# Transformer block with linear attention and top-4 routed neuron feed-forward

A Trainium2 kernel in raw Bass, and a series of changes to it. Each change is traced through the code, then its result is given.

The kernel works on 19 tiles of 119 rows, and a front loop pipelined over all engines computes layer norms, attention with exp and relu features, and the logits from which four neurons are picked per row for each of two products. For each product, `rank` and `slots` give every pick a slot in blocks of 64 rows per neuron, and `tables` builds the slot-to-row table in `PB[1]` as a sum of products of `HOT_LO`, from the Scalar engine, and `HOT_HI`, from the Vector engine, which carries the row number. `experts` gathers rows through that table with Pool DMAs, transposes them, multiplies each block by the weights that `ETAB` selects and stores the results, which are then gathered back and combined with the routing weights. Most working buffers have two parts chosen by the tile's parity j. Named semaphores, counted per tile and carried on from the first table to the second by `q * NT`, order the engines.

## The inputs

The reference program's inputs, by name, type and shape:

~~~text
x: float32 [128, 3, 64, 64]
cls_tok: float32 [1, 1, 192]
L0_tok_W: float32 [192, 768]
L0_tok_b: float32 [192]
L0_tok_pos: float32 [1, 16, 192]
L0_attn_w_qkv: float32 [576, 192]
L0_attn_w_proj: float32 [192, 192]
L0_attn_b_proj: float32 [192]
L0_ffn_f_know: float32 [128, 192, 128]
L0_ffn_r_know: float32 [128, 128, 192]
L0_ffn_W_fk: float32 [192, 64]
L0_ffn_b_fk: float32 [64]
L0_ffn_W_rk: float32 [192, 64]
L0_ffn_b_rk: float32 [64]
L0_ffn_emb_fk: float32 [128, 64]
L0_ffn_emb_rk: float32 [128, 64]
~~~

## The kernel

This version passes the check below. Parts that the changes do not touch are left out, as marked.

~~~python
import concourse.bass as bass
from concourse import mybir
from contextlib import ExitStack
B, NPOS, D = 128, 17, 192
IMGS = 7
P = IMGS * NPOS
NT = -(-B // IMGS)
KC = 6
HC = D // 2
NH, DH = 12, 16
NN, R, DS, K = 128, 128, 64, 4
BS = 64
NBLK = -(-(NT * P * K // BS + NN) // 8) * 8
ITS = NBLK // 8
ROWS = NBLK * BS
HI = ROWS // 128
MAXB = -(-NT * P // BS)
PARTS = NT - 3
FCOLS = NN * R // PARTS
CI, CM, CO, CU, CE, CB, CT, CP, CN, CG = 0, 128, 247, 375, 503, 505, 505 + NBLK, 505 + NBLK + MAXB, 506 + NBLK + MAXB, 634 + NBLK + MAXB
CR = CG + 96
NC = CR + NT
MAGIC = 1.5 * 2 ** 23
def constants(np):
    c = np.zeros((128, NC), np.float32)
    p = np.arange(128)
    c[:, CI:CI + 128] = np.eye(128)
    c[:, CM:CM + P] = (p[:, None] // NPOS) == (np.arange(P)[None] // NPOS)
    c[:, CO:CO + 128] = p[None]
    c[:, CU:CU + 128] = p[:, None] < p[None]
    c[:, CE] = (p // DH) % 2 == 0
    c[:, CE + 1] = (p // DH) % 2 == 1
    c[:, CB:CB + NBLK] = np.arange(NBLK)[None]
    c[:, CT:CT + MAXB] = BS * np.arange(MAXB)[None]
    c[:, CP] = ROWS + p
    c[:, CN:CN + 128] = p[:, None] <= p[None]
    c[:, CG:CG + 96] = (p[:, None] // DH) == (np.arange(96)[None] // DH)
    c[:, CR:CR + NT] = np.arange(NT)[None] * P + p[:, None]
    return c
def vit_block(nc, xt_d, wt_d, bias_d, wqkv_d, wproj_d, bproj_d, wmid_d, bmid_d, emb_d, f_d, r_d, const_d, out_d):
    f32, bf16, i32, u32 = mybir.dt.float32, mybir.dt.bfloat16, mybir.dt.int32, mybir.dt.uint32
    ALU, ACT, AX = mybir.AluOpType, mybir.ActivationFunctionType, mybir.AxisListType
    ds = bass.ds
    ctx = ExitStack()
    with ctx:
        def sb(name, shape, dt=f32):
            return ctx.enter_context(nc.sbuf_tensor(name, shape, dt))
        def ps(name):
            return ctx.enter_context(nc.psum_tensor(name, [128, 512], f32))
        def sem(name):
            return ctx.enter_context(nc.semaphore(name))
        x2_d = nc.dram_tensor("x2", [NT * P, D], f32, kind="Internal").ap()
        ys_d = nc.dram_tensor("ys", [ROWS, R], f32, kind="Internal").ap()
        h_d = nc.dram_tensor("h", [NT * P, R], f32, kind="Internal").ap()
        zs_d = nc.dram_tensor("zs", [ROWS, D], f32, kind="Internal").ap()
        W = sb("W", [128, NN * 2 * R])
        CST = sb("CST", [128, NC])
        H = sb("H", [P, NT, D])
        X2W = sb("X2W", [128, NT * D])
        X2 = X2W[0:P].rearrange("p (t d) -> p t d", d=D)
        XBT = X2W[:, 0:2048].rearrange("p (g c) -> p g c", g=4)
        M = sb("M", [P, NT, 2 * NN], bf16)
        MPRE = sb("MPRE", [P, NT + 1, 2 * NN], bf16)
        XBW = sb("XBW", [128, 8 * D])
        XB = XBW[:].rearrange("p (g a d) -> p g a d", g=4, a=2)
        HOT_HI = XBW[0:P, 0:8 * HI].rearrange("p (j k n) -> p j k n", j=2, k=K)
        TOPA = sb("TOPA", [P, NT, 2, K])
        IDXF = sb("IDXF", [P, NT, 2 * K])
        ZS = sb("ZS", [P, NT, 2])
        WTS = sb("WTS", [P, NT, 2, K])
        WSUM = sb("WSUM", [P, NT, 2])
        SLOT = sb("SLOT", [P, 2, NT, K])
        LOHI = sb("LOHI", [P, 2, 2, K])
        IDST = sb("IDST", [128, 2, K], i32)
        IDG = sb("IDG", [128, 4, 2], i32)
        TAB = sb("TAB", [128, 2, HI], i32)
        HSTG = sb("HSTG", [P, 2, R])
        G = sb("G", [128, 2, K, D])
        YB = [t[0:BS].rearrange("p (b d) -> p b d", d=D) for t in (G[:].rearrange("p j k d -> p (j k d)"), X2W[:, 2048:2048 + 8 * D])]
        JUNK = sb("JUNK", [P, K, NN], bf16)
        HOT_LO = [t[0:P, 0:2 * K * NN].rearrange("p (j k n) -> p j k n", j=2, k=K) for t in (G[:].rearrange("p j k d -> p (j k d)"), X2W)]
        SQ = sb("SQ", [P, K, NN])
        NB = sb("NB", [128, 2], bf16)
        NBF = sb("NBF", [128, 2])
        NBR = sb("NBR", [128, 2, 128], bf16)
        END = sb("END", [128, 2])
        GE = sb("GE", [128, 2, NBLK], bf16)
        ETF = sb("ETF", [1, 2, NBLK])
        ETAB = sb("ETAB", [1, 2, NBLK], i32)
        UB = sb("UB", [128, 128], bf16)
        UIB = sb("UIB", [128, 128], bf16)
        ONES = sb("ONES", [128, 128], bf16)
        THR = sb("THR", [128, MAXB])
        TICK = sb("TICK", [128, 5])
        used = [NN * R]
        def front(parts, shape, dt=f32):
            n = 1
# ... lines 98 to 109 left out
        XT = front(128, [2, KC, P])
        WT = front(128, [KC, D])
        WQKV = front(HC, [2, 3 * D])
        WPROJ = front(HC, [2, D])
        WMID = front(HC, [2, 2 * DS])
        BMID = front(128, [2])
        EMB = front(128, [2 * DS])
        ESQ = front(128, [2 * DS])
        ENS = front(128, [6, 2])
        EBD = front(128, [2 * NN])
        BIASE = front(P, [2, D])
        BPROJ = front(P, [D])
        LNC = front(P, [4])
        Y = front(P, [2, D])
        X2P = front(P, [2, D])
        YT = front(HC, [2, 2, P])
        QK = front(HC, [2, 4, P])
        Q = front(HC, [2, 2, 2, P])
        EX = front(HC, [4, P])
        RX = front(HC, [4, P])
        V32 = front(P, [2, NH, 2 * DH])
        KS = front(HC, [2, IMGS])
        QKS = front(HC, [2, P])
        SM = front(P, [3, 2, 2, P])
        RD = front(HC, [2, P])
        OT = front(HC, [2, 2, P])
        X2T = front(HC, [2, 2, P])
        MID = front(128, [2, P])
        L = front(P, [2, 2 * NN])
        EJ = front(P, [2, NN])
        ST = front(P, [2, 6])
        MV = front(P, [4, 2])
        RS = front(P, [4, 6])
        TOPP = front(P, [2, 2, 8])
        IDXP = front(P, [2, 2, 8], u32)
        IDXS = front(P, [2, 2 * K])
        NM = front(P, [2, 2])
        MP = front(P, [2, NN], bf16)
        ID = CST[:, CI:CI + 128]
        IMASK = CST[0:P, CM:CM + P]
        IOTA = CST[0:P, CO:CO + NN]
        PB = [ps(f"PB{i}") for i in range(8)]
        PE_PROJ, PE_E = PB[0][0:P, 0:D], PB[1][0:P, 0:D]
        PE_YT = PB[3][0:HC, 0:2 * P].rearrange("p (c t) -> p c t", c=2)
        PE_X2T = PB[3][0:HC, 2 * P:4 * P].rearrange("p (c t) -> p c t", c=2)
        PE_QK = PB[2][0:HC, 0:4 * P].rearrange("p (c t) -> p c t", c=4)
        PE_S = [PB[3 + r][0:P, 0:4 * P].rearrange("p (c e t) -> p c e t", c=2, e=2) for r in range(3)]
        PE_V = PB[6][0:P, 0:D]
        PE_O = PB[6][0:HC, 0:2 * P].rearrange("p (c t) -> p c t", c=2)
        PE_DEN = PB[0][0:HC, D:D + 2 * P].rearrange("p (c t) -> p c t", c=2)
        PE_L, PE_MID = PB[7][0:P, 0:2 * NN], PB[7][:, 2 * NN:2 * NN + P]
        names = """met1 met3 metf metr loaded consts_in misc_set eb_sq eb_sum eb_sqrt eb_n1 eb_n2 eb_n3 eb_n4 eb_n5 eb_norm eb_T eb_ready
            x_in0 x_in1 emb_done emb_evac st1 stats1 rs1a rs1b rs1c rs1d rs1e rs1f rstd1 y_ready yT_done yT_evac qk_done act_qk qk_ready
            v_done v_ready s_done s_masked o_done o_rec oT_ready den_done qmask_ready ks_ready qks_ready pick0 pick1 hb_ready proj_done h2_ready st2 stats2
            rs2a rs2b rs2c rs2d rs2e rs2f rstd2 x2_ready x2_kept x2T_done x2T_evac mid_done mid_evac log_done log_evac max_done idx_done
            topk_done idx_kept negmax z_done m_ready mpre_ready
            f_in f_in_upper r_in x2_stored cnt_done nb_cmp nb_ready nbr_ready base_done end_ready ge_ready etab_done etf_ready etab_ready
            w1 w2 w3 w4 w5 w6 weights_ready
            rank_done slot_ready sc1 sc2 sc3 hi_ready lohi_ready lo_sq hot_lo hot_hi hot_used tab_done tab_ready
            gidx_ready gath0 gath1 comb1 comb2 comb3 hstg_ready h_stored0 h_stored1
            g2idx_ready g2a0 g2a1 comb21 comb22 comb23 comb24 out_ready out_stored""".split()
        S = {n: sem(n) for n in names}
        class Stage:
            def __init__(self, n):
                self.idx_ready = sem(f"{n}_idx_ready")
                self.rows_in = [sem(f"{n}_rows_in{i}") for i in range(4)]
                self.rows_T, self.rows_T_evac = sem(f"{n}_rows_T"), sem(f"{n}_rows_T_evac")
                self.mm_done, self.mm_evac = sem(f"{n}_mm_done"), sem(f"{n}_mm_evac")
                self.stored = [sem(f"{n}_stored{i}") for i in range(2)]
        FEAT, REST = Stage("feat"), Stage("rest")
        block = ctx.enter_context(nc.Block())
        def need(eng, s, val):
            if not isinstance(val, int) or val > 0:
                eng.wait_ge(S[s] if isinstance(s, str) else s, val)
        def apart(eng):
            eng.wait_ge(S["consts_in"], 16)
        def tile_loop(eng, body, first, last, head, tail):
            assert (last + 1 - tail - first - head) % 2 == 0 and (first + head) % 2 == 0
            for i in range(first, first + head):
                body(i, i % 2)
            with eng.Fori(0, (last + 1 - tail - first - head) // 2) as u:
                body(u * 2 + (first + head), 0)
                body(u * 2 + (first + head + 1), 1)
            for i in range(last + 1 - tail, last + 1):
                body(i, i % 2)
        def front_loop(eng, body):
            tile_loop(eng, body, 0, NT + 4, 6, 6)
        def on(i, s):
            return not isinstance(i, int) or 0 <= i - s < NT
        def pair_sem(i, j):
            return 8 * (i - j) + 16
        @block.sync
        def _(sp):
            sp.dma_start(CST[:], const_d).then_inc(S["consts_in"], 16)
            for dst, src in ((WT, wt_d), (BIASE, bias_d), (WQKV, wqkv_d), (EMB, emb_d),
                             (BMID[:, 0:1], bmid_d), (WPROJ, wproj_d), (BPROJ, bproj_d), (WMID, wmid_d)):
                sp.dma_start(dst, src).then_inc(S["loaded"], 16)
            def load_x(i, j):
                need(sp, "emb_done", i - 1)
                sp.dma_start(XT[:, j], xt_d[ds(i, 1)].rearrange("a p c t -> (a p) c t")).then_inc(S[f"x_in{j}"], 16)
                if not isinstance(i, int):
                    part = i - 2
                    sp.dma_start(W[0:HC, ds(part * FCOLS, FCOLS)], f_d[:, ds(part * FCOLS, FCOLS)]).then_inc(S["f_in"], 16)
            tile_loop(sp, load_x, 0, NT - 1, 2, 1)
            sp.wait_ge(S["x2_kept"], NT)
            sp.dma_start(x2_d.rearrange("(t p) d -> p t d", p=P), X2).then_inc(S["x2_stored"], 16)
            sp.wait_ge(S["m_ready"], 2 * NT)
            sp.wait_ge(S["z_done"], NT)
            sp.wait_ge(S["x2_kept"], NT)
            sp.wait_ge(S["idx_kept"], NT)
            sp.wait_ge(S["negmax"], NT)
            for q in (2, 3):
                sp.dma_start(W[0:HC, q * 8192:(q + 1) * 8192], f_d[:, q * 8192:(q + 1) * 8192]).then_inc(S["f_in_upper"], 16)
            def experts(st, dst, n):
                def step(i, j):
                    need(sp, st.mm_evac, 2 * i + 2)
                    sp.dma_start(dst[ds(i * 8 * BS, 8 * BS)].rearrange("(b p) d -> p b d", p=BS),
                                 YB[j][:, :, 0:n]).then_inc(st.stored[j], 16)
                tile_loop(sp, step, 0, ITS - 1, 2, 2)
            experts(FEAT, ys_d, R)
            sp.wait_ge(FEAT.mm_done, 2 * ITS)
            for q in range(4):
                sp.dma_start(W[:, q * 6144:(q + 1) * 6144], r_d[:, q * 6144:(q + 1) * 6144]).then_inc(S["r_in"], 16)
            def store_h(i, j):
                need(sp, "hstg_ready", i + 1)
                sp.dma_start(h_d[ds(i * P, P)], HSTG[:, j]).then_inc(S[f"h_stored{j}"], 16)
            tile_loop(sp, store_h, 0, NT - 1, 2, 1)
            experts(REST, zs_d, D)
            def store(i, j):
                need(sp, "out_ready", i + 1)
                sp.dma_start(out_d[ds(i, 1)].rearrange("a t d -> (a t) d"),
                             H[:, ds(i, 1)].rearrange("p a d -> p (a d)")).then_inc(S["out_stored"], 16)
            tile_loop(sp, store, 0, NT - 1, 2, 1)
            sp.wait_ge(S["out_stored"], 16 * NT)
        @block.tensor
        def _(pe):
# ... lines 246 to 248 left out
            pe.wait_ge(S["eb_norm"], 1)
            tr(PB[7][:, 0:128], ESQ, ID).then_inc(S["eb_T"], 1)
            def step(i, j):
                a, b, c, d, e, ja, jb, jc, jd, je = i - 1, i - 2, i - 3, i - 4, i - 5, 1 - j, j, 1 - j, j, 1 - j
# ... lines 253 to 311 left out
                if on(i, 4):
                    need(pe, "mid_evac", d + 1)
                    if isinstance(d, int) and d == 0:
                        pe.wait_ge(S["eb_ready"], 1)
                    mm(PE_L, MID[:, jd], EBD, start=True, stop=True).then_inc(S["log_done"], 1)
                if on(i, 2):
                    need(pe, "v_ready", a + 1 if on(i, 1) else b + 1)
# ... lines 319 to 328 left out
            pe.wait_ge(S["mpre_ready"], NT)
            pe.wait_ge(S["misc_set"], 1)
            for q in range(2):
                last = mm(PB[0][:, q:q + 1], MPRE[:, NT, q * NN:(q + 1) * NN], ONES[0:P, 0:1], start=True, stop=True)
            last.then_inc(S["cnt_done"], 1)
            pe.wait_ge(S["nbr_ready"], 1)
            mm(PB[0][:, 2:4], UIB[:], NB[:], start=True, stop=True).then_inc(S["base_done"], 1)
            pe.wait_ge(S["ge_ready"], 1)
            for q in range(2):
                last = mm(PB[6 + q][0:1, 0:NBLK], ONES[:, 0:1], GE[:, q], start=True, stop=True)
            last.then_inc(S["etab_done"], 1)
            def rank(q, i, j):
                need(pe, "slot_ready", i - 1 + q * NT)
                o = PB[2 + j][0:P, 0:NN]
                mm(o, NBR[:, q, 0:P], UB[:], start=True, stop=False)
                mm(o, UB[0:P, 0:P], M[:, ds(i, 1), q * NN:(q + 1) * NN].rearrange("p a n -> p (a n)"), start=False, stop=False)
                mm(o, ONES[0:P, 0:P], MPRE[:, ds(i, 1), q * NN:(q + 1) * NN].rearrange("p a n -> p (a n)"),
                   start=False, stop=True).then_inc(S["rank_done"], 1)
            def table(q, i, j):
                need(pe, "hot_lo", i + 1 + q * NT)
                need(pe, "hot_hi", i + 1 + q * NT)
                for k in range(K):
                    last = mm(PB[1][:, 0:HI], HOT_LO[q][:, j, k], HOT_HI[:, j, k], start=isinstance(i, int) and i + k == 0,
                              stop=isinstance(i, int) and i == NT - 1 and k == K - 1)
                last.then_inc(S["hot_used"], 1)
            def tables(q):
                rank(q, 0, 0)
                rank(q, 1, 1)
                def step(i, j):
                    table(q, i, j)
                    if not isinstance(i, int) or i + 2 < NT:
                        rank(q, i + 2, j)
                tile_loop(pe, step, 0, NT - 1, 2, 3)
            tables(0)
            def experts(st, q, na, m, n, wcol):
                def turn(i, j, h):
                    need(pe, st.rows_in[2 * j + h], 16 * (i - j) + 32)
                    need(pe, st.rows_T_evac, 2 * i + h - 3)
                    for a in range(2):
                        for cc in range(na):
                            t = a * na + cc
                            last = tr(PB[2 * j + h][0:m, t * 128:(t + 1) * 128], XB[:, 2 * j + h, a, cc * m:(cc + 1) * m], ID)
                    last.then_inc(st.rows_T, 1)
                def product(i, j, h):
                    _, e = nc.values_load_multi_w_load_instructions(ETAB[0:1, q, ds(i * 8 + 4 * h, 4)], engines=[mybir.EngineType.PE],
                                                                    min_val=0, max_val=(NN - 1) * wcol,
                                                                    skip_runtime_bounds_check_because="ETAB is clamped to the last neuron")
                    need(pe, st.rows_T_evac, 2 * i + h + 1)
                    need(pe, st.mm_evac, 2 * i + h - 1)
                    for b in range(4):
                        o = PB[4 + 2 * h + b // 2][0:BS, (b % 2) * n:(b % 2) * n + n]
                        for cc in range(na):
                            col = ((b // 2) * na + cc) * 128 + (b % 2) * BS
                            last = mm(o, XBT[0:m, 2 * j + h, col:col + BS], W[0:m, ds(e[b] + cc * n, n)], start=(cc == 0), stop=(cc == na - 1))
                    last.then_inc(st.mm_done, 1)
                turn(0, 0, 0)
                def step(i, j):
                    turn(i, j, 1)
                    product(i, j, 0)
                    if not isinstance(i, int) or i + 1 < ITS:
                        turn(i + 1, 1 - j, 0)
                    product(i, j, 1)
                tile_loop(pe, step, 0, ITS - 1, 2, 2)
            pe.wait_ge(S["etab_ready"], 1)
            pe.wait_ge(S["f_in"], 16 * PARTS)
            pe.wait_ge(S["f_in_upper"], 32)
            experts(FEAT, 0, 2, HC, R, 2 * R)
            tables(1)
            pe.wait_ge(S["r_in"], 64)
            experts(REST, 1, 1, 128, D, D)
        @block.scalar
        def _(act):
            A = nc.scalar.activation
# ... lines 402 to 405 left out
            def step(i, j):
                a, b, c, d, e, ja, jb, jc, jd, je = i - 1, i - 2, i - 3, i - 4, i - 5, 1 - j, j, 1 - j, j, 1 - j
                if on(i, 1):
                    need(act, "yT_done", a + 1)
                    need(act, "v_done", a - 1)
                    nc.scalar.copy(YT[:, ja], PE_YT).then_inc(S["yT_evac"], 1)
                if on(i, 5):
                    need(act, "negmax", e + 1)
                    need(act, "z_done", e)
                    for q in range(2):
                        last = A(EJ[:, q], L[:, je, q * NN:(q + 1) * NN], ACT.Exp, bias=NM[:, je, q:q + 1],
                                 accum_out=ZS[:, ds(e, 1), q:q + 1].rearrange("p a q -> p (a q)"))
                    last.then_inc(S["z_done"], 1)
                if on(i, 1):
                    need(act, "qk_done", a + 1)
                    need(act, "qk_ready", a)
                    A(EX, PE_QK, ACT.Exp)
                    A(RX, PE_QK, ACT.Relu).then_inc(S["act_qk"], 1)
                    need(act, "v_done", a + 1)
                    need(act, "o_done", a - 1)
                    if isinstance(a, int) and a == 0:
                        act.wait_ge(S["misc_set"], 1)
                    v32 = V32[:, ja].rearrange("p (h e) d -> p h e d", e=2)
                    v = PE_V.rearrange("p (h e d) -> p h e d", e=2, d=DH)
                    nc.scalar.copy(v32[:, :, 0, 0:DH], v[:, :, 0])
                    nc.scalar.copy(v32[:, :, 1, DH:2 * DH], v[:, :, 1]).then_inc(S["v_ready"], 1)
                if on(i, 4):
                    need(act, "x2T_done", d + 1)
                    need(act, "mid_done", d - 1)
                    nc.scalar.copy(X2T[:, jd], PE_X2T).then_inc(S["x2T_evac"], 1)
                if on(i, 1):
                    need(act, "qk_ready", a + 1)
                    need(act, "s_done", 3 * (a - 1))
                    for odd in range(2):
                        last = A(Q[:, ja, :, odd], QK[:, ja, 0:2], ACT.Copy, scale=CST[0:HC, CE + odd:CE + odd + 1])
                    last.then_inc(S["qmask_ready"], 1)
                if on(i, 4):
                    need(act, "mid_done", d + 1)
                    need(act, "log_done", d - 1)
                    A(MID[:, jd], PE_MID, ACT.Identity, bias=BMID[:, 0:1]).then_inc(S["mid_evac"], 1)
                    need(act, "log_done", d + 1)
                    need(act, "idx_done", d - 1)
                    nc.scalar.copy(L[:, jd], PE_L).then_inc(S["log_evac"], 1)
            front_loop(act, step)
            def tables(q):
                def step(i, j):
                    need(act, "lohi_ready", i + 1 + q * NT)
                    need(act, "hot_lo", i + q * NT)
                    for k in range(K):
                        last = A(SQ[:, k], IOTA, ACT.Square, bias=LOHI[:, j, 1, k:k + 1])
                    last.then_inc(S["lo_sq"], 1)
                    need(act, "lo_sq", i + 1 + q * NT)
                    need(act, "hot_used", i - 1 + q * NT)
                    A(HOT_LO[q][:, j], SQ[:], ACT.Relu, scale=-1.0, bias=1.0).then_inc(S["hot_lo"], 1)
                tile_loop(act, step, 0, NT - 1, 2, 3)
            tables(0)
            act.wait_ge(S["w1"], 1)
            A(WTS[:], WTS[:], ACT.Exp).then_inc(S["w2"], 1)
            def experts(st, q, m, w):
                def stage(i, j, h):
                    nc.scalar.copy(IDG[:, 2 * j + h], TAB[:, q, ds(i * 4 + 2 * h, 2)]).then_inc(st.idx_ready, 1)
                act.wait_ge(S["tab_ready"], q + 1)
                for g in range(4):
                    stage(g // 2, g // 2, g % 2)
                def step(i, j):
                    for h in range(2):
                        need(act, st.rows_T, 2 * i + h + 1)
                        if not isinstance(i, int) or i + 2 < ITS:
                            stage(i + 2, j, h)
                        need(act, st.mm_done, 2 * i + h - 3)
                        nc.scalar.copy(XBT[0:m, 2 * j + h, 0:w], PB[2 * j + h][0:m, 0:w]).then_inc(st.rows_T_evac, 1)
                tile_loop(act, step, 0, ITS - 1, 2, 2)
            experts(FEAT, 0, HC, 512)
# ... lines 479 to 481 left out
        def _(dve):
            V = nc.vector
# ... lines 484 to 498 left out
            V.tensor_tensor(BIASE[:, 0], BIASE[:, 0], BIASE[:, 1], ALU.add).then_inc(S["misc_set"], 1)
            V.tensor_tensor(ESQ, EMB, EMB, ALU.mult).then_inc(S["eb_sq"], 1)
            dve.wait_ge(S["eb_sq"], 1)
            V.tensor_reduce(ENS[:, 0], ESQ.rearrange("p (q d) -> p q d", q=2), axis=AX.X, op=ALU.add).then_inc(S["eb_sum"], 1)
# ... lines 503 to 506 left out
            dve.wait_ge(S["eb_n2"], 1)
            V.tensor_tensor(ENS[:, 3], ENS[:, 3], ENS[:, 0], ALU.mult).then_inc(S["eb_n3"], 1)
            dve.wait_ge(S["eb_n3"], 1)
            V.tensor_tensor(ENS[:, 3], ENS[:, 3], ENS[:, 1], ALU.add).then_inc(S["eb_n4"], 1)
            dve.wait_ge(S["eb_n4"], 1)
            V.tensor_scalar(ENS[:, 4], ENS[:, 3], 0.5, 1e-8, ALU.mult, ALU.add).then_inc(S["eb_n5"], 1)
            dve.wait_ge(S["eb_n5"], 1)
            V.reciprocal(ENS[:, 5], ENS[:, 4]).then_inc(S["eb_n5"], 1)
            dve.wait_ge(S["eb_n5"], 2)
            V.tensor_tensor(ESQ.rearrange("p (q d) -> p q d", q=2), EMB.rearrange("p (q d) -> p q d", q=2),
                            ENS[:, 5].rearrange("p (q o) -> p q o", o=1).broadcast_to([128, 2, DS]), ALU.mult).then_inc(S["eb_norm"], 1)
            dve.wait_ge(S["eb_T"], 1)
            V.tensor_copy(EBD[0:DS, 0:NN], PB[7][0:DS, 0:NN])
            V.tensor_copy(EBD[DS:128, NN:2 * NN], PB[7][DS:128, 0:NN]).then_inc(S["eb_ready"], 1)
            dve.wait_ge(S["misc_set"], 1)
            def row(buf, t):
                return buf[:, ds(t, 1)].rearrange("p a d -> p (a d)")
            def pick(e, je, k):
                for q in range(2):
                    m, at = MP[:, q], IDXS[:, je, q * K + k:q * K + k + 1]
                    if k == 0:
                        need(dve, "m_ready", 2 * e)
                        V.tensor_scalar(m, IOTA, at, None, ALU.is_equal).then_inc(S[f"pick{q}"], 1)
                    else:
                        need(dve, f"pick{q}", e * (K - 1) + k)
                        V.scalar_tensor_tensor(row(M, e)[:, q * NN:(q + 1) * NN] if k == K - 1 else m, IOTA, at, m,
                                               ALU.is_equal, ALU.add).then_inc(S[f"pick{q}" if k < K - 1 else "m_ready"], 1)
            def step(i, j):
                a, b, c, d, e, ja, jb, jc, jd, je = i - 1, i - 2, i - 3, i - 4, i - 5, 1 - j, j, 1 - j, j, 1 - j
                if on(i, 1):
                    need(dve, "rstd1", a + 1)
                    need(dve, "yT_done", a - 1)
                    V.tensor_scalar(Y[:, ja], row(H, a), MV[:, ja, 0:1], RS[:, ja, 5:6], ALU.subtract, ALU.mult).then_inc(S["y_ready"], 1)
                if on(i, 4):
                    need(dve, "rstd2", d + 1)
# ... lines 542 to 582 left out
                if on(i, 1):
                    need(dve, "act_qk", a + 1)
                    need(dve, "s_done", 3 * (a - 1))
                    V.scalar_tensor_tensor(QK[:, ja], EX, 1.0, RX, ALU.min, ALU.add).then_inc(S["qk_ready"], 1)
                if on(i, 5):
                    need(dve, "topk_done", e + 1)
# ... lines 589 to 597 left out
                if on(i, 1):
                    need(dve, "ks_ready", a + 1)
                    need(dve, "den_done", a)
                    V.tensor_tensor(QKS.rearrange("p c (m t) -> p (c m) t", m=IMGS), QK[:, ja, 0:2].rearrange("p c (m t) -> p (c m) t", m=IMGS),
                                    KS.rearrange("p c (m o) -> p (c m) o", o=1).broadcast_to([HC, 2 * IMGS, NPOS]),
                                    ALU.mult).then_inc(S["qks_ready"], 1)
                if on(i, 0):
                    apart(dve)
# ... lines 606 to 615 left out
                def mask(r):
                    need(dve, "s_done", 3 * b + r + 1)
                    V.tensor_tensor(SM[:, r].rearrange("p c e t -> p (c e) t"), PE_S[r].rearrange("p c e t -> p (c e) t"),
                                    IMASK.rearrange("p (o t) -> p o t", o=1).broadcast_to([P, 4, P]), ALU.mult).then_inc(S["s_masked"], 1)
                if on(i, 2):
                    need(dve, "o_done", b)
# ... lines 622 to 625 left out
                if on(i, 2):
# ... lines 627 to 629 left out
                    need(dve, "proj_done", b - 1)
                    V.tensor_tensor(OT[:, jb], PE_O, RD, ALU.mult).then_inc(S["oT_ready"], 1)
            front_loop(dve, step)
            dve.wait_ge(S["cnt_done"], 1)
            for q in range(2):
                V.tensor_scalar(THR[:], CST[:, CT:CT + MAXB], PB[0][:, q:q + 1], 0.0, ALU.is_lt, ALU.add,
                                accum_out=NBF[:, q:q + 1]).then_inc(S["nb_cmp"], 1)
                dve.wait_ge(S["nb_cmp"], q + 1)
            V.tensor_copy(NB[:], NBF[:]).then_inc(S["nb_ready"], 1)
            for q in range(2):
                last = V.tensor_scalar(NBR[:, q], ONES[:], NBF[:, q:q + 1], float(BS), ALU.mult, ALU.mult)
            last.then_inc(S["nbr_ready"], 1)
            dve.wait_ge(S["base_done"], 1)
            V.tensor_copy(END[:], PB[0][:, 2:4]).then_inc(S["end_ready"], 1)
            dve.wait_ge(S["end_ready"], 1)
            for q in range(2):
                last = V.tensor_scalar(GE[:, q], CST[:, CB:CB + NBLK], END[:, q:q + 1], None, ALU.is_ge)
            last.then_inc(S["ge_ready"], 1)
            def slots(q, i, j):
                need(dve, "rank_done", i + 1 + q * NT)
                for k in range(K):
                    last = V.scalar_tensor_tensor(JUNK[:, k], IOTA, IDXF[:, ds(i, 1), q * K + k:q * K + k + 1].rearrange("p a k -> p (a k)"),
                                                  PB[2 + j][0:P, 0:NN], ALU.is_equal, ALU.mult,
                                                  accum_out=SLOT[:, q, ds(i, 1), k:k + 1].rearrange("p a k -> p (a k)"))
                last.then_inc(S["slot_ready"], 1)
            def split(q, i, j):
                n = i + 1 + q * NT
                at = SLOT[:, q, ds(i, 1)].rearrange("p a k -> p (a k)")
                hi, lo = LOHI[:, j, 0], LOHI[:, j, 1]
                need(dve, "slot_ready", n)
                need(dve, "lo_sq", n - 2)
                V.tensor_scalar(hi, at, 1 / 128, -63.5 / 128, ALU.mult, ALU.add).then_inc(S["sc1"], 1)
                need(dve, "sc1", n)
                V.tensor_scalar(hi, hi, MAGIC, None, ALU.add).then_inc(S["sc2"], 1)
                need(dve, "sc2", n)
                V.tensor_scalar(hi, hi, MAGIC, None, ALU.subtract).then_inc(S["hi_ready"], 1)
                need(dve, "hi_ready", n)
                V.scalar_tensor_tensor(lo, hi, 128.0, at, ALU.mult, ALU.subtract).then_inc(S["lohi_ready"], 1)
            def hot_hi(q, i, j):
                need(dve, "hot_used", i - 1 + q * NT)
                for k in range(K):
                    last = V.tensor_scalar(HOT_HI[:, j, k], CST[0:P, CB:CB + HI], LOHI[:, j, 0, k:k + 1], CST[0:P, ds(CR + i, 1)],
                                           ALU.is_equal, ALU.mult)
                last.then_inc(S["hot_hi"], 1)
            def table(q):
                dve.wait_ge(S["hot_used"], NT * (q + 1))
                V.tensor_copy(TAB[:, q], PB[1][:, 0:HI]).then_inc(S["tab_ready"], 1)
            def tables0(i, j):
                slots(0, i, j)
                split(0, i, j)
                hot_hi(0, i, j)
            tile_loop(dve, tables0, 0, NT - 1, 2, 3)
            table(0)
            dve.wait_ge(S["etab_done"], 1)
            for q in range(2):
                last = V.tensor_scalar(ETF[:, q], PB[6 + q][0:1, 0:NBLK], float(NN - 1), float((2 * R, D)[q]), ALU.min, ALU.mult)
            last.then_inc(S["etf_ready"], 1)
            dve.wait_ge(S["etf_ready"], 1)
            V.tensor_copy(ETAB[:], ETF[:]).then_inc(S["etab_ready"], 1)
            dve.wait_ge(S["z_done"], NT)
            V.tensor_tensor(WTS[:], TOPA[:], TOPA[:, :, :, 0:1].broadcast_to([P, NT, 2, K]), ALU.subtract).then_inc(S["w1"], 1)
            V.reciprocal(ZS[:], ZS[:]).then_inc(S["w3"], 1)
            dve.wait_ge(S["w2"], 1)
            dve.wait_ge(S["w3"], 1)
            def over_k(t):
                return t[:].rearrange("p t (q o) -> p t q o", o=1).broadcast_to([P, NT, 2, K])
            V.tensor_tensor(WTS[:], WTS[:], over_k(ZS), ALU.mult).then_inc(S["w4"], 1)
            dve.wait_ge(S["w4"], 1)
            V.tensor_reduce(WSUM[:], WTS[:], axis=AX.X, op=ALU.add).then_inc(S["w5"], 1)
# ... lines 699 to 702 left out
            dve.wait_ge(S["w6"], 1)
            V.tensor_tensor(WTS[:], WTS[:], over_k(WSUM), ALU.mult).then_inc(S["weights_ready"], 1)
            def experts(st, n):
                def step(i, j):
                    if not isinstance(i, int) or i >= 2:
                        dve.wait_ge(st.stored[j], 8 * (i - j))
                    for h in range(2):
                        need(dve, st.mm_done, 2 * i + h + 1)
                        for u in range(2):
                            last = V.tensor_copy(YB[j][:, 4 * h + 2 * u:4 * h + 2 * u + 2, 0:n],
                                                 PB[4 + 2 * h + u][0:BS, 0:2 * n].rearrange("p (b n) -> p b n", b=2))
                        last.then_inc(st.mm_evac, 1)
                tile_loop(dve, step, 0, ITS - 1, 2, 2)
            experts(FEAT, R)
            dve.wait_ge(S["weights_ready"], 1)
            def idx1(i, j):
                if not isinstance(i, int) or i >= 2:
                    dve.wait_ge(S[f"gath{j}"], 32 * (i - j))
                V.tensor_copy(IDST[0:P, j], SLOT[:, 0, ds(i, 1)].rearrange("p a k -> p (a k)")).then_inc(S["gidx_ready"], 1)
            def weight(i, q, k):
                return WTS[:, ds(i, 1), q, k:k + 1].rearrange("p a k -> p (a k)")
            def combine1(i, j):
                dve.wait_ge(S[f"gath{j}"], 32 * (i - j) + 64)
                if not isinstance(i, int) or i >= 2:
                    dve.wait_ge(S[f"h_stored{j}"], 8 * (i - j))
                g, h = G[0:P, j], HSTG[:, j]
                V.tensor_scalar(h, g[:, 0, 0:R], weight(i, 0, 0), None, ALU.mult).then_inc(S["comb1"], 1)
                need(dve, "comb1", i + 1)
                V.scalar_tensor_tensor(h, g[:, 1, 0:R], weight(i, 0, 1), h, ALU.mult, ALU.add).then_inc(S["comb2"], 1)
                need(dve, "comb2", i + 1)
                V.scalar_tensor_tensor(h, g[:, 2, 0:R], weight(i, 0, 2), h, ALU.mult, ALU.add).then_inc(S["comb3"], 1)
                need(dve, "comb3", i + 1)
                V.scalar_tensor_tensor(h, g[:, 3, 0:R], weight(i, 0, 3), h, ALU.mult, ALU.add).then_inc(S["hstg_ready"], 1)
            idx1(0, 0)
            idx1(1, 1)
            def middle(i, j):
                slots(1, i, j)
                split(1, i, j)
                hot_hi(1, i, j)
                combine1(i, j)
                if not isinstance(i, int) or i + 2 < NT:
                    idx1(i + 2, j)
            tile_loop(dve, middle, 0, NT - 1, 2, 3)
            table(1)
            experts(REST, D)
            def idx2(i, j):
                if not isinstance(i, int) or i >= 2:
                    dve.wait_ge(S[f"g2a{j}"], 32 * (i - j))
                V.tensor_copy(IDST[0:P, j], SLOT[:, 1, ds(i, 1)].rearrange("p a k -> p (a k)")).then_inc(S["g2idx_ready"], 1)
            def finish(i, j):
                dve.wait_ge(S[f"g2a{j}"], 32 * (i - j) + 64)
                for k in range(K):
                    last = V.scalar_tensor_tensor(row(H, i), G[0:P, j, k], weight(i, 1, k), row(H, i), ALU.mult, ALU.add)
                    if k < K - 1:
                        last.then_inc(S[f"comb2{k + 1}"], 1)
                        need(dve, f"comb2{k + 1}", i + 1)
                last.then_inc(S["out_ready"], 1)
                if not isinstance(i, int) or i + 2 < NT:
                    idx2(i + 2, j)
# ... lines 762 to 765 left out
        def _(pool):
            GP = nc.gpsimd
            pool.wait_ge(S["consts_in"], 16)
            pool.wait_ge(S["misc_set"], 1)
            def rstd(m, r, s, t):
                def c(k):
                    return RS[:, r, k:k + 1]
# ... lines 773 to 775 left out
                need(pool, s + "b", t + 1)
                GP.tensor_tensor(c(2), c(1), c(1), ALU.mult).then_inc(S[s + "c"], 1)
                need(pool, s + "c", t + 1)
                GP.tensor_tensor(c(3), c(2), c(0), ALU.mult).then_inc(S[s + "d"], 1)
                need(pool, s + "d", t + 1)
                GP.tensor_tensor(c(4), c(3), LNC[:, 0:1], ALU.mult).then_inc(S[s + "e"], 1)
                need(pool, s + "e", t + 1)
                GP.tensor_tensor(c(3), c(4), LNC[:, 2:3], ALU.add).then_inc(S[s + "f"], 1)
                need(pool, s + "f", t + 1)
                GP.tensor_tensor(c(5), c(3), c(1), ALU.mult).then_inc(S["rstd" + s[2]], 1)
            def step(i, j):
                a, b, c, d, e, ja, jb, jc, jd, je = i - 1, i - 2, i - 3, i - 4, i - 5, 1 - j, j, 1 - j, j, 1 - j
                if on(i, 4):
                    need(pool, "x2_ready", d + 1)
                    GP.tensor_copy(X2[:, ds(d, 1)].rearrange("p a d -> p (a d)"), X2P[:, jd]).then_inc(S["x2_kept"], 1)
                if on(i, 3):
                    need(pool, "stats2", c + 1)
                    need(pool, "x2_ready", c - 1)
                    rstd(2 + jc, 2 + jc, "rs2", c)
                if on(i, 5):
                    need(pool, "topk_done", e + 1)
                    GP.tensor_copy(IDXF[:, ds(e, 1)].rearrange("p a k -> p (a k)"), IDXS[:, je]).then_inc(S["idx_kept"], 1)
                if on(i, 2):
                    need(pool, "y_ready", b + 1)
                    h = H[:, ds(b, 1)].rearrange("p a d -> p (a d)")
                    GP.tensor_tensor(h, h, BPROJ, ALU.add).then_inc(S["hb_ready"], 1)
                if on(i, 0):
                    need(pool, "stats1", i + 1)
                    need(pool, "y_ready", i - 1)
                    rstd(j, j, "rs1", i)
                if on(i, 5):
                    need(pool, "m_ready", 2 * e + 2)
                    need(pool, "mpre_ready", e)
                    GP.tensor_tensor(MPRE[:, ds(e + 1, 1)].rearrange("p a n -> p (a n)"), MPRE[:, ds(e, 1)].rearrange("p a n -> p (a n)"),
                                     M[:, ds(e, 1)].rearrange("p a n -> p (a n)"), ALU.add).then_inc(S["mpre_ready"], 1)
            front_loop(pool, step)
            def meet(site, col, n):
                need(pool, f"met{site}", n)
                GP.tensor_tensor(TICK[:, col:col + 1], TICK[:, 4:5], TICK[:, 4:5], ALU.add).then_inc(S[f"met{site}"], 1)
            def off(ids, j, k):
                return bass.IndirectOffsetOnAxis(ap=ids[:, j, k:k + 1], axis=0)
            def experts(st, site, col, src, n):
                def step(i, j):
                    for h in range(2):
                        need(pool, st.idx_ready, 2 * i + h + 1)
                        need(pool, st.rows_T, 2 * i + h - 3)
                        meet(site, col, 2 * i + h)
                        for a in range(2):
                            pool.indirect_dma_start(out=XB[:, 2 * j + h, a, 0:n], out_offset=None, in_=src, in_offset=off(IDG, 2 * j + h, a),
                                                    bounds_check=NT * P - 1, oob_is_err=False).then_inc(st.rows_in[2 * j + h], 16)
                tile_loop(pool, step, 0, ITS - 1, 2, 2)
# ... lines 827 to 830 left out
            def gather_y(i, j):
                need(pool, "gidx_ready", i + 1)
                need(pool, "hstg_ready", i - 1)
                meet(1, 1, i)
                for k in range(K):
                    pool.indirect_dma_start(out=G[:, j, k, 0:R], out_offset=None, in_=ys_d, in_offset=off(IDST, j, k),
                                            bounds_check=ROWS - 1, oob_is_err=False).then_inc(S[f"gath{j}"], 16)
# ... lines 838 to 843 left out
            def gather_z(i, j):
                need(pool, "g2idx_ready", i + 1)
                need(pool, "out_ready", i - 1)
                meet(3, 3, i)
                for k in range(K):
                    pool.indirect_dma_start(out=G[:, j, k], out_offset=None, in_=zs_d, in_offset=off(IDST, j, k),
                                            bounds_check=ROWS - 1, oob_is_err=False).then_inc(S[f"g2a{j}"], 16)
            tile_loop(pool, gather_z, 0, NT - 1, 2, 1)
def kernel(x, cls_tok, L0_tok_W, L0_tok_b, L0_tok_pos, L0_attn_w_qkv, L0_attn_w_proj, L0_attn_b_proj, L0_ffn_f_know,
# ... lines 853 to 862 left out
    def halves(w):
        return w.reshape(2, HC, -1).transpose(1, 0, 2)
# ... lines 865 to 884 left out
    args = [nc.dram_tensor(k, v.shape, mybir.dt.from_np(v.dtype), kind="ExternalInput").ap() for k, v in arrays.items()]
    out = nc.dram_tensor("out", [NT, P, D], mybir.dt.float32, kind="ExternalOutput").ap()
# ... lines 887 to 890 left out
~~~

## The check

Each version is built for the chip and then run in the instruction-level simulator with its race detector on. The run must end, and the outputs must be finite and agree with the reference within bounds. A version can fail by a data race (a PSUM bank conflict among them), a semaphore race, a deadlock, NaN or inf, wrong values, a read of memory that it has not written, or a refusal by the build. The simulator fills memory that was never written with NaN and refuses most reads of bytes that still belong to an earlier tile.

## Change 1, to the kernel above

~~~diff
--- before.py
+++ after.py
@@ -667,10 +667,8 @@
                 V.scalar_tensor_tensor(lo, hi, 128.0, at, ALU.mult, ALU.subtract).then_inc(S["lohi_ready"], 1)
             def hot_hi(q, i, j):
                 need(dve, "hot_used", i - 1 + q * NT)
-                for k in range(K):
-                    last = V.tensor_scalar(HOT_HI[:, j, k], CST[0:P, CB:CB + HI], LOHI[:, j, 0, k:k + 1], CST[0:P, ds(CR + i, 1)],
-                                           ALU.is_equal, ALU.mult)
-                last.then_inc(S["hot_hi"], 1)
+                V.tensor_tensor(HOT_HI[:, j], CST[0:P, CB:CB + HI].rearrange("p (o n) -> p o n", o=1).broadcast_to([P, K, HI]),
+                                LOHI[:, j, 0].rearrange("p (k o) -> p k o", o=1).broadcast_to([P, K, HI]), ALU.is_equal).then_inc(S["hot_hi"], 1)
             def table(q):
                 dve.wait_ge(S["hot_used"], NT * (q + 1))
                 V.tensor_copy(TAB[:, q], PB[1][:, 0:HI]).then_inc(S["tab_ready"], 1)
~~~

The change replaces the K `tensor_scalar` calls in `hot_hi`, which compare and then multiply by a `CST` column, with one broadcast `tensor_tensor` comparison. Two things are to be checked: whether the broadcast operands pair each `LOHI[:, j, 0]` entry with its own k plane of `HOT_HI[:, j]`, and whether the products of `HOT_LO` and `HOT_HI` summed in `PB[1]` carry each token's row number.

`HOT_HI[:, j]` is 119 by 4 by 136. The view `"p (o n) -> p o n"` of the `CB` columns repeats 0 to 135 over the four planes, and `"p (k o) -> p k o"` of `LOHI[:, j, 0]` repeats entry k along the 136 columns. Each plane is compared with its own entry, so the pairing is right.

`SQ` is the square of `IOTA` plus `lo`, and `HOT_LO` is its `ACT.Relu` with `scale=-1.0, bias=1.0`: 1 at the matching column, and 0 elsewhere, where the square is at least 1. The removed calls multiplied the comparison by `CST[0:P, ds(CR + i, 1)]`, which `constants` fills with the row number, tile times `P` plus p. Now both factors are only 0 or 1, so `PB[1]` holds 1 for a filled slot and 0 for an empty one.

`table` copies this into `TAB`, `stage` copies it into `IDG`, and the gathers in Pool's `experts` fetch row 1 for every filled slot. All 2261 rows then combine products of row 1's data, which are finite and, for every row but row 1, wrong.

Verdict: it gives wrong values.

Result: the version gave wrong values.

~~~text
output 0 (128, 17, 192): relative error 3.346e-01 (under 2e-2 is asked for); farthest at (43, 10, 0): 1.482155442237854 for -0.9455418586730957
~~~

## Change 2, to the kernel above

~~~diff
--- before.py
+++ after.py
@@ -18,8 +18,8 @@
 PARTS = NT - 3
 FCOLS = NN * R // PARTS
 CI, CM, CO, CU, CE, CB, CT, CP, CN, CG = 0, 128, 247, 375, 503, 505, 505 + NBLK, 505 + NBLK + MAXB, 506 + NBLK + MAXB, 634 + NBLK + MAXB
-CR = CG + 96
-NC = CR + NT
+CR, CQ = CG + 96, CG + 96 + NT
+NC = CQ + NT
 MAGIC = 1.5 * 2 ** 23
 def constants(np):
     c = np.zeros((128, NC), np.float32)
@@ -36,6 +36,7 @@
     c[:, CN:CN + 128] = p[:, None] <= p[None]
     c[:, CG:CG + 96] = (p[:, None] // DH) == (np.arange(96)[None] // DH)
     c[:, CR:CR + NT] = np.arange(NT)[None] * P + p[:, None]
+    c[:, CQ:CQ + NT] = -c[:, CR:CR + NT]
     return c
 def vit_block(nc, xt_d, wt_d, bias_d, wqkv_d, wproj_d, bproj_d, wmid_d, bmid_d, emb_d, f_d, r_d, const_d, out_d):
     f32, bf16, i32, u32 = mybir.dt.float32, mybir.dt.bfloat16, mybir.dt.int32, mybir.dt.uint32
@@ -77,7 +78,7 @@
         HSTG = sb("HSTG", [P, 2, R])
         G = sb("G", [128, 2, K, D])
         YB = [t[0:BS].rearrange("p (b d) -> p b d", d=D) for t in (G[:].rearrange("p j k d -> p (j k d)"), X2W[:, 2048:2048 + 8 * D])]
-        JUNK = sb("JUNK", [P, K, NN], bf16)
+        JUNK = sb("JUNK", [P, 2, K, NN], bf16)
         HOT_LO = [t[0:P, 0:2 * K * NN].rearrange("p (j k n) -> p j k n", j=2, k=K) for t in (G[:].rearrange("p j k d -> p (j k d)"), X2W)]
         SQ = sb("SQ", [P, K, NN])
         NB = sb("NB", [128, 2], bf16)
@@ -85,7 +86,6 @@
         NBR = sb("NBR", [128, 2, 128], bf16)
         END = sb("END", [128, 2])
         GE = sb("GE", [128, 2, NBLK], bf16)
-        ETF = sb("ETF", [1, 2, NBLK])
         ETAB = sb("ETAB", [1, 2, NBLK], i32)
         UB = sb("UB", [128, 128], bf16)
         UIB = sb("UIB", [128, 128], bf16)
@@ -163,7 +163,7 @@
             v_done v_ready s_done s_masked o_done o_rec oT_ready den_done qmask_ready ks_ready qks_ready pick0 pick1 hb_ready proj_done h2_ready st2 stats2
             rs2a rs2b rs2c rs2d rs2e rs2f rstd2 x2_ready x2_kept x2T_done x2T_evac mid_done mid_evac log_done log_evac max_done idx_done
             topk_done idx_kept negmax z_done m_ready mpre_ready
-            f_in f_in_upper r_in x2_stored cnt_done nb_cmp nb_ready nbr_ready base_done end_ready ge_ready etab_done etf_ready etab_ready
+            f_in f_in_upper r_in x2_stored cnt_done nb_cmp nb_ready nbr_ready base_done end_ready ge_ready etab_done etab_ready
             w1 w2 w3 w4 w5 w6 weights_ready
             rank_done slot_ready sc1 sc2 sc3 hi_ready lohi_ready lo_sq hot_lo hot_hi hot_used tab_done tab_ready
             gidx_ready gath0 gath1 comb1 comb2 comb3 hstg_ready h_stored0 h_stored1
@@ -335,7 +335,7 @@
             mm(PB[0][:, 2:4], UIB[:], NB[:], start=True, stop=True).then_inc(S["base_done"], 1)
             pe.wait_ge(S["ge_ready"], 1)
             for q in range(2):
-                last = mm(PB[6 + q][0:1, 0:NBLK], ONES[:, 0:1], GE[:, q], start=True, stop=True)
+                last = mm(PB[6 + q][0:1, 0:NBLK], UB[:, NN - 1:NN], GE[:, q], start=True, stop=True)
             last.then_inc(S["etab_done"], 1)
             def rank(q, i, j):
                 need(pe, "slot_ready", i - 1 + q * NT)
@@ -447,6 +447,10 @@
                     need(act, "idx_done", d - 1)
                     nc.scalar.copy(L[:, jd], PE_L).then_inc(S["log_evac"], 1)
             front_loop(act, step)
+            act.wait_ge(S["etab_done"], 1)
+            for q in range(2):
+                last = A(ETAB[:, q], PB[6 + q][0:1, 0:NBLK], ACT.Copy, scale=float((2 * R, D)[q]))
+            last.then_inc(S["etab_ready"], 1)
             def tables(q):
                 def step(i, j):
                     need(act, "lohi_ready", i + 1 + q * NT)
@@ -456,7 +460,7 @@
                     last.then_inc(S["lo_sq"], 1)
                     need(act, "lo_sq", i + 1 + q * NT)
                     need(act, "hot_used", i - 1 + q * NT)
-                    A(HOT_LO[q][:, j], SQ[:], ACT.Relu, scale=-1.0, bias=1.0).then_inc(S["hot_lo"], 1)
+                    A(HOT_LO[q][:, j], SQ[:], ACT.Relu, scale=CST[0:P, ds(CQ + i, 1)], bias=CST[0:P, ds(CR + i, 1)]).then_inc(S["hot_lo"], 1)
                 tile_loop(act, step, 0, NT - 1, 2, 3)
             tables(0)
             act.wait_ge(S["w1"], 1)
@@ -647,8 +651,9 @@
             last.then_inc(S["ge_ready"], 1)
             def slots(q, i, j):
                 need(dve, "rank_done", i + 1 + q * NT)
+                need(dve, "slot_ready", i - 1 + q * NT)
                 for k in range(K):
-                    last = V.scalar_tensor_tensor(JUNK[:, k], IOTA, IDXF[:, ds(i, 1), q * K + k:q * K + k + 1].rearrange("p a k -> p (a k)"),
+                    last = V.scalar_tensor_tensor(JUNK[:, j, k], IOTA, IDXF[:, ds(i, 1), q * K + k:q * K + k + 1].rearrange("p a k -> p (a k)"),
                                                   PB[2 + j][0:P, 0:NN], ALU.is_equal, ALU.mult,
                                                   accum_out=SLOT[:, q, ds(i, 1), k:k + 1].rearrange("p a k -> p (a k)"))
                 last.then_inc(S["slot_ready"], 1)
@@ -667,25 +672,19 @@
                 V.scalar_tensor_tensor(lo, hi, 128.0, at, ALU.mult, ALU.subtract).then_inc(S["lohi_ready"], 1)
             def hot_hi(q, i, j):
                 need(dve, "hot_used", i - 1 + q * NT)
-                for k in range(K):
-                    last = V.tensor_scalar(HOT_HI[:, j, k], CST[0:P, CB:CB + HI], LOHI[:, j, 0, k:k + 1], CST[0:P, ds(CR + i, 1)],
-                                           ALU.is_equal, ALU.mult)
-                last.then_inc(S["hot_hi"], 1)
+                V.tensor_tensor(HOT_HI[:, j], CST[0:P, CB:CB + HI].rearrange("p (o n) -> p o n", o=1).broadcast_to([P, K, HI]),
+                                LOHI[:, j, 0].rearrange("p (k o) -> p k o", o=1).broadcast_to([P, K, HI]), ALU.is_equal).then_inc(S["hot_hi"], 1)
             def table(q):
                 dve.wait_ge(S["hot_used"], NT * (q + 1))
                 V.tensor_copy(TAB[:, q], PB[1][:, 0:HI]).then_inc(S["tab_ready"], 1)
             def tables0(i, j):
-                slots(0, i, j)
+                if not isinstance(i, int) or i + 1 < NT:
+                    slots(0, i + 1, 1 - j)
                 split(0, i, j)
                 hot_hi(0, i, j)
+            slots(0, 0, 0)
             tile_loop(dve, tables0, 0, NT - 1, 2, 3)
             table(0)
-            dve.wait_ge(S["etab_done"], 1)
-            for q in range(2):
-                last = V.tensor_scalar(ETF[:, q], PB[6 + q][0:1, 0:NBLK], float(NN - 1), float((2 * R, D)[q]), ALU.min, ALU.mult)
-            last.then_inc(S["etf_ready"], 1)
-            dve.wait_ge(S["etf_ready"], 1)
-            V.tensor_copy(ETAB[:], ETF[:]).then_inc(S["etab_ready"], 1)
             dve.wait_ge(S["z_done"], NT)
             V.tensor_tensor(WTS[:], TOPA[:], TOPA[:, :, :, 0:1].broadcast_to([P, NT, 2, K]), ALU.subtract).then_inc(S["w1"], 1)
             V.reciprocal(ZS[:], ZS[:]).then_inc(S["w3"], 1)
~~~

The change moves the row number from `HOT_HI` to `HOT_LO`, has the Scalar engine write `ETAB` from a sum over a `UB` column, and runs the first table's `slots` one tile ahead with a two-part `JUNK`. Two things are to be checked: whether the `UB[:, NN - 1:NN]` sum equals the clamped count, and whether the early `slots` calls keep `JUNK` writes ordered and every wait reachable.

In `rank`, `mm(o, NBR[:, q, 0:P], UB[:], start=True, stop=False)` gives neuron n the blocks of the neurons before it, so column n of `UB` is 1 for p below n. Column 127 leaves out partition 127 alone. `GE` is 1 where the block is at or past `END`, which never falls with p. If `GE` at 127 is 0, nothing is lost; if it is 1, all 128 are 1 and the sum is 127. That equals the clamped count. The Scalar engine scales it into `ETAB`, and its `etab_ready` precedes the Tensor engine's loads.

`HOT_LO` becomes the Relu of row minus row times `SQ`: the row at the match, zero elsewhere.

`slots(0, i + 1, 1 - j)` waits for `rank_done` at i + 2. That `rank` follows at most `table` of tile i - 1, whose `hot_hi` closed turn i - 1, so the wait is met. Within a table, a `JUNK` half was last written two tiles earlier, which `need(dve, "slot_ready", i - 1 + q * NT)` counts. Entering the second table, half 0 was last written by tile 18, whose count of 19 `split` awaited, and half 1 by tile 17, whose count of 18 is covered by tile 1's wait for 19.

Verdict: it passes the check.

Result: the version passed the check.

## Change 3, on top of change 2

~~~diff
--- before.py
+++ after.py
@@ -36,7 +36,6 @@
     c[:, CN:CN + 128] = p[:, None] <= p[None]
     c[:, CG:CG + 96] = (p[:, None] // DH) == (np.arange(96)[None] // DH)
     c[:, CR:CR + NT] = np.arange(NT)[None] * P + p[:, None]
-    c[:, CQ:CQ + NT] = -c[:, CR:CR + NT]
     return c
 def vit_block(nc, xt_d, wt_d, bias_d, wqkv_d, wproj_d, bproj_d, wmid_d, bmid_d, emb_d, f_d, r_d, const_d, out_d):
     f32, bf16, i32, u32 = mybir.dt.float32, mybir.dt.bfloat16, mybir.dt.int32, mybir.dt.uint32
@@ -734,13 +733,15 @@
                 V.scalar_tensor_tensor(h, g[:, 3, 0:R], weight(i, 0, 3), h, ALU.mult, ALU.add).then_inc(S["hstg_ready"], 1)
             idx1(0, 0)
             idx1(1, 1)
+            slots(1, 0, 0)
             def middle(i, j):
-                slots(1, i, j)
-                split(1, i, j)
-                hot_hi(1, i, j)
+                if not isinstance(i, int) or i + 1 < NT:
+                    slots(1, i + 1, 1 - j)
                 combine1(i, j)
                 if not isinstance(i, int) or i + 2 < NT:
                     idx1(i + 2, j)
+                split(1, i, j)
+                hot_hi(1, i, j)
             tile_loop(dve, middle, 0, NT - 1, 2, 3)
             table(1)
             experts(REST, D)
~~~

The change deletes the line of `constants` that fills the `CQ` columns and, in `middle`, runs `slots` one tile ahead with `split` and `hot_hi` after `combine1`. Two things are to be checked: whether `slots(1, i + 1, 1 - j)` writes a `JUNK` half whose earlier writes have finished, and whether `HOT_LO` is the row number at the matching column and zero elsewhere.

`slots` for tile t of the second table waits for `slot_ready` at t + 18. From tile 1 on, that count covers the first table's 19 tiles and this table's tiles through t - 2, and so the last writer of the same `JUNK` half. For tile 0, half 0 was last written by the first table's tile 18, whose count of 19 `split` awaited. The halves are ordered.

`HOT_LO` is `ACT.Relu` of `SQ` times the `CQ` column plus the `CR` column. `c` starts as `np.zeros`, so the `CQ` scale is now 0 and all 128 columns of `HOT_LO` hold the row number. Each column of `PB[1]` then holds, on every partition, the sum of the rows of up to 128 picks.

Rows 0 to 2260, four picks each, sum to about 10.2 million, an average of 75,000 over 136 columns, against `bounds_check=NT * P - 1`, which is 2260. With `oob_is_err=False` such gathers transfer nothing. `HOT_HI` covered only `XBW[0:P]`, so partitions 119 to 127 of `XB` are unwritten NaN when `turn(0, 0, 0)` transposes them into `PB[0]`.

Verdict: it produces NaN or inf.

Result: the version produced NaN or inf.

~~~text
NonfiniteError: PB0 has 3456 nan elements, 7.03125%
~~~

## Change 4, on top of change 2

~~~diff
--- before.py
+++ after.py
@@ -198,6 +198,11 @@
             return not isinstance(i, int) or 0 <= i - s < NT
         def pair_sem(i, j):
             return 8 * (i - j) + 16
+        def hot_hi(eng, ns, q, i, j):
+            need(eng, "lohi_ready", i + 1 + q * NT)
+            need(eng, "hot_used", i - 1 + q * NT)
+            ns.tensor_tensor(HOT_HI[:, j], CST[0:P, CB:CB + HI].rearrange("p (o n) -> p o n", o=1).broadcast_to([P, K, HI]),
+                             LOHI[:, j, 0].rearrange("p (k o) -> p k o", o=1).broadcast_to([P, K, HI]), ALU.is_equal).then_inc(S["hot_hi"], 1)
         @block.sync
         def _(sp):
             sp.dma_start(CST[:], const_d).then_inc(S["consts_in"], 16)
@@ -734,13 +739,15 @@
                 V.scalar_tensor_tensor(h, g[:, 3, 0:R], weight(i, 0, 3), h, ALU.mult, ALU.add).then_inc(S["hstg_ready"], 1)
             idx1(0, 0)
             idx1(1, 1)
+            slots(1, 0, 0)
             def middle(i, j):
-                slots(1, i, j)
-                split(1, i, j)
-                hot_hi(1, i, j)
+                if not isinstance(i, int) or i + 1 < NT:
+                    slots(1, i + 1, 1 - j)
                 combine1(i, j)
                 if not isinstance(i, int) or i + 2 < NT:
                     idx1(i + 2, j)
+                split(1, i, j)
+                hot_hi(1, i, j)
             tile_loop(dve, middle, 0, NT - 1, 2, 3)
             table(1)
             experts(REST, D)
~~~

The change adds a `hot_hi` with engine arguments ahead of the engine blocks and, in `middle`, runs `slots` one tile ahead with `split` and `hot_hi` after `combine1`. Two things are to be checked: whether each three-argument `hot_hi` call reaches a definition that accepts it, and whether the `slot_ready` wait orders the writes of each `JUNK` half when `slots` leads by a tile.

The added `def hot_hi(eng, ns, q, i, j):` belongs to the body of `vit_block`. The Vector block keeps its own `def hot_hi(q, i, j):`, ahead of `tables0` and `middle`, and a name bound in an inner function hides the outer one there. The calls `hot_hi(0, i, j)` and `hot_hi(1, i, j)` are nested in that block, so both reach the three-argument definition, and each tile still adds one to the `hot_hi` semaphore.

In turn i of `middle`, `slots(1, i + 1, 1 - j)` waits for `slot_ready` at i + 19. The first table supplied 19, so the count covers this table's tiles 0 to i - 1, and tile i - 1 was the last writer of that `JUNK` half. Tile i may still be writing, but into the other half. By then 20 + i calls have been issued, so the wait is met. For `slots(1, 0, 0)`, half 0 was last written by tile 18, whose count of 19 `split` awaited; for tile 1, tile 17's count of 18 lies below the awaited 19.

`rank_done` at i + 21 needs at most `table` of tile i - 1, whose `hot_hi` closed turn i - 1.

Verdict: it passes the check.

Result: the version passed the check.

## Change 5, on top of change 2

~~~diff
--- before.py
+++ after.py
@@ -734,13 +734,15 @@
                 V.scalar_tensor_tensor(h, g[:, 3, 0:R], weight(i, 0, 3), h, ALU.mult, ALU.add).then_inc(S["hstg_ready"], 1)
             idx1(0, 0)
             idx1(1, 1)
+            slots(1, 0, 0)
             def middle(i, j):
-                slots(1, i, j)
-                split(1, i, j)
-                hot_hi(1, i, j)
+                if not isinstance(i, int) or i + 1 < NT:
+                    slots(1, i + 1, 1 - j)
                 combine1(i, j)
                 if not isinstance(i, int) or i + 2 < NT:
                     idx1(i + 2, j)
+                split(1, i, j)
+                hot_hi(1, i, j)
             tile_loop(dve, middle, 0, NT - 1, 2, 3)
             table(1)
             experts(REST, D)
~~~

The change issues `slots(1, 0, 0)` before `middle`, has each turn call `slots` for the next tile, and places `split` and `hot_hi` after `combine1` and `idx1`. Two things are to be checked: whether the waits among `slots`, `rank`, `table`, `hot_hi` and `combine1` can all be met in the new order, and whether successive writes of each `JUNK` half are ordered by `slot_ready`.

After the first table `rank_done` stands at 19. `rank(q, 0, 0)` and `rank(q, 1, 1)` come before any `table` of the second, and their `slot_ready` waits of 18 and 19 are already met, so `slots(1, 0, 0)` and turn 0's `slots` find 20 and 21. From turn 1 on, `slots(1, i + 1, 1 - j)` waits for i + 21. That `rank` follows `table` of tile i - 1, whose `split` and `hot_hi` closed turn i - 1, and it needs `slot_ready` at i + 19, through tile i - 1. `hot_hi` for tile i awaits `hot_used` of tile i - 2, already fed. `combine1` awaits gathers whose indices `idx1` wrote two turns earlier or before the loop. No wait points forward.

For `JUNK`, tile t awaits `slot_ready` at t + 18. With 19 from the first table this covers tile t - 2, the last writer of the same half, while tile t - 1 uses the other half. At the seam, tile 0 follows tile 18, whose 19 `split` awaited, and tile 1 follows tile 17, count 18 against 19.

Verdict: it passes the check.

Result: the version passed the check.

## Change 6, on top of change 5

~~~diff
--- before.py
+++ after.py
@@ -78,7 +78,7 @@
         HSTG = sb("HSTG", [P, 2, R])
         G = sb("G", [128, 2, K, D])
         YB = [t[0:BS].rearrange("p (b d) -> p b d", d=D) for t in (G[:].rearrange("p j k d -> p (j k d)"), X2W[:, 2048:2048 + 8 * D])]
-        JUNK = sb("JUNK", [P, 2, K, NN], bf16)
+        JUNK = sb("JUNK", [P, K, NN], bf16)
         HOT_LO = [t[0:P, 0:2 * K * NN].rearrange("p (j k n) -> p j k n", j=2, k=K) for t in (G[:].rearrange("p j k d -> p (j k d)"), X2W)]
         SQ = sb("SQ", [P, K, NN])
         NB = sb("NB", [128, 2], bf16)
@@ -651,9 +651,8 @@
             last.then_inc(S["ge_ready"], 1)
             def slots(q, i, j):
                 need(dve, "rank_done", i + 1 + q * NT)
-                need(dve, "slot_ready", i - 1 + q * NT)
                 for k in range(K):
-                    last = V.scalar_tensor_tensor(JUNK[:, j, k], IOTA, IDXF[:, ds(i, 1), q * K + k:q * K + k + 1].rearrange("p a k -> p (a k)"),
+                    last = V.scalar_tensor_tensor(JUNK[:, k], IOTA, IDXF[:, ds(i, 1), q * K + k:q * K + k + 1].rearrange("p a k -> p (a k)"),
                                                   PB[2 + j][0:P, 0:NN], ALU.is_equal, ALU.mult,
                                                   accum_out=SLOT[:, q, ds(i, 1), k:k + 1].rearrange("p a k -> p (a k)"))
                 last.then_inc(S["slot_ready"], 1)
~~~

The change gives `JUNK` a single buffer in place of two halves and removes the `slot_ready` wait at the head of `slots`. Two things are to be checked: whether the writes of `JUNK[:, k]` by `slots` for consecutive tiles are ordered by some remaining wait, and whether `rank_done` and `slot_ready` still order each `PB[2 + j]` between `rank` and `slots`.

`slots(0, 0, 0)` issues four writes, `JUNK[:, 0]` to `JUNK[:, 3]`, and the last increments `slot_ready`. The next Vector call is turn 0 of `tables0`, which opens with `slots(0, i + 1, 1 - j)`, tile 1, writing the same four planes. Its only wait is `rank_done` at 2. `rank(q, 1, 1)` supplies that count; it asks for `slot_ready` at 0, which `need` drops, and no `table` stands before it on the Tensor engine. Thus nothing ties tile 1's writes to the end of tile 0's. `split(0, i, j)`, which awaits `slot_ready`, comes only afterwards. The two writes of `JUNK` are a data race.

`PB[2 + j]` stays guarded: `slots` reads it after `rank_done` at `i + 1 + q * NT`, and `rank` rewrites it after `slot_ready` at `i - 1 + q * NT`, which counts the reader two tiles earlier.

`slots(1, 0, 0)` and the call after it form the same unordered pair, but the first table runs earlier. `JUNK` is only the discarded product, and the wanted sum goes to `SLOT`, so a chip's results would not suffer; the check's rule is broken.

Verdict: it fails with a data race.

Result: the version failed with a data race.

~~~text
RaceCondition: Single-core race (core 0)
WRITE(JUNK) without proper synchronization with prior op WRITE(JUNK) which is DVE instruction #628, but this WRITE is only synchronized with DVE instructions through #627.
Prior Instruction I-4158 : DVE TensorScalarPtr wait:S[rank_done]>=1 out=[dt.bfloat16@JUNK_set:[[512, 119], [1, 128]], dt.float32@SLOT_set:[[152, 119], [1, 1]]] in=[dt.float32@CST_set+247:[[1076, 119], [1, 128]], dt.float32@IDXF_set:[[152, 119], [1, 1]], dt.float32@PB2_set:[[512, 119], [1, 128]]] op0=AluOpType.is_equal reverse0=False op1=AluOpType.mult reverse1=False apply_transpose=False is_tensor_scalar_addr=False is_scalar_tensor_tensor=True is_tensor_tensor_scan=False negate_second_output=False 
[cut]
~~~

## Change 7, to the kernel above

~~~diff
--- before.py
+++ after.py
@@ -735,13 +735,15 @@
                 V.scalar_tensor_tensor(h, g[:, 3, 0:R], weight(i, 0, 3), h, ALU.mult, ALU.add).then_inc(S["hstg_ready"], 1)
             idx1(0, 0)
             idx1(1, 1)
+            slots(1, 0, 0)
             def middle(i, j):
-                slots(1, i, j)
-                split(1, i, j)
-                hot_hi(1, i, j)
+                if not isinstance(i, int) or i + 1 < NT:
+                    slots(1, i + 1, 1 - j)
                 combine1(i, j)
                 if not isinstance(i, int) or i + 2 < NT:
                     idx1(i + 2, j)
+                split(1, i, j)
+                hot_hi(1, i, j)
             tile_loop(dve, middle, 0, NT - 1, 2, 3)
             table(1)
             experts(REST, D)
~~~

The change issues `slots(1, 0, 0)` before `middle`, has each turn call `slots` for the next tile, and moves `split` and `hot_hi` behind `combine1` and `idx1`. Two things are to be checked: whether the `rank_done` count that `slots(1, i + 1, 1 - j)` awaits can be reached before that turn's `hot_hi`, and whether consecutive `slots` calls write `JUNK[:, k]` with a wait between them.

The first table leaves `rank_done` at 19. In turn i the new call waits for i + 21. For turn 0 that is `rank(q, 1, 1)`, issued before any `table` of the second product. For later turns the `rank` of tile i + 1 follows `table` of tile i - 1, whose `hot_hi` closed turn i - 1. The count is reached without this turn's `hot_hi`.

`JUNK` is `[P, K, NN]`, one buffer for all tiles. `slots(1, 0, 0)` waits for `rank_done` at 20 and writes `JUNK[:, k]` for k from 0 to 3. The next Vector instructions are turn 0's `slots(1, i + 1, 1 - j)`, which wait for 21 and write the same planes. `rank(q, 1, 1)` asks for `slot_ready` at 19, already supplied by the first table, so 21 says nothing about `slots(1, 0, 0)`. The wait on `slot_ready` at 20 is in `split(1, i, j)`, now behind the second set of writes. The pair on `JUNK` is unordered, a data race.

The sums go to `SLOT` and the `JUNK` product is discarded, so a chip's values would not suffer; the check still refuses the pair.

Verdict: it fails with a data race.

Result: the version failed with a data race.

~~~text
RaceCondition: Single-core race (core 0)
WRITE(JUNK) without proper synchronization with prior op WRITE(JUNK) which is DVE instruction #1005, but this WRITE is only synchronized with DVE instructions through #998.
Prior Instruction I-4452 : DVE TensorScalarPtr wait:S[rank_done]>=20 out=[dt.bfloat16@JUNK_set:[[512, 119], [1, 128]], dt.float32@SLOT_set+76:[[152, 119], [1, 1]]] in=[dt.float32@CST_set+247:[[1057, 119], [1, 128]], dt.float32@IDXF_set+4:[[152, 119], [1, 1]], dt.float32@PB2_set:[[512, 119], [1, 128]]] op0=AluOpType.is_equal reverse0=False op1=AluOpType.mult reverse1=False apply_transpose=False is_tensor_scalar_addr=False is_scalar_tensor_tensor=True is_tensor_tensor_scan=False negate_second_output=False 
[cut]
~~~

## Change 8, to the kernel above

~~~diff
--- before.py
+++ after.py
@@ -335,7 +335,7 @@
             mm(PB[0][:, 2:4], UIB[:], NB[:], start=True, stop=True).then_inc(S["base_done"], 1)
             pe.wait_ge(S["ge_ready"], 1)
             for q in range(2):
-                last = mm(PB[6 + q][0:1, 0:NBLK], ONES[:, 0:1], GE[:, q], start=True, stop=True)
+                last = mm(PB[6 + q][0:1, 0:NBLK], UB[:, NN - 1:NN], GE[:, q], start=True, stop=True)
             last.then_inc(S["etab_done"], 1)
             def rank(q, i, j):
                 need(pe, "slot_ready", i - 1 + q * NT)
@@ -447,6 +447,10 @@
                     need(act, "idx_done", d - 1)
                     nc.scalar.copy(L[:, jd], PE_L).then_inc(S["log_evac"], 1)
             front_loop(act, step)
+            act.wait_ge(S["etab_done"], 1)
+            for q in range(2):
+                last = A(ETAB[:, q], PB[6 + q][0:1, 0:NBLK], ACT.Copy, scale=float((2 * R, D)[q]))
+            last.then_inc(S["etab_ready"], 1)
             def tables(q):
                 def step(i, j):
                     need(act, "lohi_ready", i + 1 + q * NT)
~~~

The change sums `GE` over a column of `UB` instead of `ONES` and adds Scalar-engine activations that write `ETAB` and increment `etab_ready`. Two things are to be checked: whether every write of `ETAB` is ordered against any other write and before the Tensor engine's loads, and whether the `UB[:, NN - 1:NN]` sum gives each block an index no greater than `NN - 1`.

`ETAB` now has two writers. The Scalar engine writes it after `etab_done`, ahead of `tables(0)`; the Vector engine's `V.tensor_copy(ETAB[:], ETF[:])` follows `table(0)`, which awaits `hot_used` at 19. That count needs all 19 `hot_lo` increments, which stand behind the Scalar write in a queue that the Trainium skill's page "PSUM — Partial Sum Buffer" calls strict FIFO. The second write therefore follows the first.

The Tensor engine's `etab_ready` wait passes at 1, the Scalar increment. Its loads in `product` come after `turn(0, 0, 0)`, which awaits gathered rows. Those need `idx_ready`, which the Scalar engine gives only after `act.wait_ge(S["w1"], 1)`, and the Vector engine's `w1` instruction stands behind its `ETAB` copy and its `PB[6 + q]` reads. Both writes precede the loads.

`rank` uses `UB` as an exclusive prefix, so column 127 is 1 for partitions 0 to 126. `END` never falls with p: where `GE` at 127 is 1, all are 1 and the sum is 127; otherwise nothing is dropped. The index is at most 127, and both engines write the same values.

Verdict: it passes the check.

Result: the version passed the check.
